# A change to a kernel

A Trainium2 kernel in raw Bass. Each change is traced through the code before it is run; then its result is given, and at the end why.

## The inputs

From the reference program:

~~~python
kernel_name = 'mk_seq_postln_d2_jaxref_r8_1ee4e5'
~~~

The reference program's inputs, by name, type and shape:

~~~text
L0_attn_x: float32 [4, 1024, 128]
L0_attn_W0: float32 [256, 128]
L0_attn_b0: float32 [256]
L0_attn_W1: float32 [256, 128]
L0_attn_b1: float32 [256]
L0_ffn_wg: float32 [8, 128]
L0_ffn_w1: float32 [8, 256, 128]
L0_ffn_w3: float32 [8, 256, 128]
L0_ffn_w2: float32 [8, 128, 256]
L1_attn_Wq: float32 [128, 512]
L1_attn_Wk: float32 [128, 64]
L1_attn_Wv: float32 [128, 64]
L1_attn_Wo: float32 [256, 128]
L1_ffn_gate_w: float32 [8, 128]
L1_ffn_gate_b: float32 [8]
L1_ffn_w1: float32 [8, 128, 256]
L1_ffn_b1: float32 [8, 256]
L1_ffn_w2: float32 [8, 256, 128]
L1_ffn_b2: float32 [8, 128]
~~~

## The kernel

This version passes the check below. Parts that the changes do not touch are left out, as marked.

~~~python
from contextlib import ExitStack
import numpy as np
import concourse.bass as bass
from concourse import mybir
F32 = mybir.dt.float32
F32R = mybir.dt.float32r
ALU = mybir.AluOpType
ACT = mybir.ActivationFunctionType
AX = mybir.AxisListType
P = 128
BATCH = 4
SEQ = 1024
CH = 512
NC = SEQ // CH
NT = SEQ // P
TPC = CH // P
E = 8
HALF = 2
UNITS = NC * E * HALF
LAG = 4
NU, NB, NX = 4, 6, 8
NP = 3
QT = 2
NQ = NT // QT
PAIRS = 5
HEADS, KV, HD = 8, 2, 32
G = HEADS // KV
ROT = HD // 4
RH = ROT // 2
NH = HEADS + KV
QKV = HEADS * HD + 2 * KV * HD
MU = G * TPC * NC
EPS = 1e-5
SCALE = float(HD) ** -0.5
def max_unit(m):
    gc, u = divmod(m, MU)
    g, qc = divmod(gc, NC)
    c, jt = divmod(u, G * TPC)
    return g, jt // TPC, qc * TPC + jt % TPC, c
def summed(k):
    return k // NT * (NT - 1) + k % NT
def unit(n):
    c, eh = divmod(n, E * HALF)
    return c, eh, slice(c * CH, (c + 1) * CH)
def woven(main, side, start, every):
    out, side = [], list(side)
    for n, step in enumerate(main):
        out.append(step)
        if n >= start and (n - start) % every == 0 and side:
            out.append(side.pop(0))
    return out + side
def recurrence_steps():
    out = []
    for k in range(2 * NC):
        out += [("gate", k), ("hidden", k), ("state", k)]
    return out + [("next_x",)] + norm_steps(0) + route_steps(0)
def norm_steps(i):
    out = []
    for c in range(NC):
        out += [("norm_turn", i, c), ("norm_apply", i, c)] + [("norm_back", i, c)] * (i < 3)
    return out
def route_steps(i):
    return [("logits", i), ("choose", i)] + [("weights", i, c) for c in range(NC)]
def first_expert_steps():
    return [("mix0", n) for n in range(UNITS + LAG)]
def second_expert_steps():
    return [("mix1", n) for n in range(UNITS + LAG)]
def project_steps():
    return norm_steps(1) + [("qkv", t) for t in range(NT)] + [("ogate", k) for k in range(KV * NC)]
def head_steps():
    turns = [[("turn_heads", q, n) for n in range(PAIRS)] for q in range(NQ)]
    maxima = [("max", m) for m in range(MU)]
    out = [("stack", 0), ("stack", 1)] + turns[0] + [("stack", 2)] + turns[1] + [("stack", 3)]
    return out + woven(turns[2] + turns[3], maxima[:MU // 2], 0, 1) + maxima[MU // 2:] + [("row", 0)]
def attention_steps():
    out, m = [], MU
    for k in range(KV * NC * NT):
        gc, t = divmod(k, NT)
        for q in range(4):
            if q % 2 == 0:
                out.append(("scores", k, q // 2))
            elif k >= 1 and q == 1:
                out.append(("values", k - 1))
            elif k >= 1:
                out.append(("sum", k - 1))
            for _ in range((2, 1, 2, 1)[q]):
                if gc < KV * NC - 1 and m < MU * (gc + 2):
                    out.append(("max", m))
                    m += 1
        if gc < KV * NC - 1 and t == NT - 2:
            out.append(("row", gc + 1))
        if gc >= 1 and t < 3:
            out.append((("take_out", "denominators", "gated")[t], gc - 1))
    last = KV * NC - 1
    return out + [("values", KV * NC * NT - 1), ("sum", KV * NC * NT - 1), ("take_out", last)]
def join_steps():
    last = KV * NC - 1
    return [("denominators", last), ("gated", last)] + [("project_out", c) for c in range(NC)] \
        + norm_steps(2) + route_steps(1)
def last_norm_steps():
    return norm_steps(3) + [("store", c) for c in range(NC)]
def build_network(nc, d, out):
    ctx = ExitStack()
    place = [nc.sbuf_base]
    def sb(name, shape, dt=F32, at=None):
        size = int(np.prod(shape[1:])) * 4
        if at is None:
            place[0] = (place[0] + 31) // 32 * 32
            at, place[0] = place[0], place[0] + size
        t = nc.alloc_sbuf_tensor_at(name, shape, dt, offset=at)
        where[name] = at
        ends.append(at + size)
        return t
    with ctx:
        where, ends = {}, []
        def sem(name):
            return ctx.enter_context(nc.semaphore(name))
        ps = ctx.enter_context(nc.psum_tensor("ps", [P, 8, CH], F32))
# ... lines 119 to 133 left out
        sin = sb("sin", [P, NT, RH])
        ident = sb("ident", [P, P])
        ones = sb("ones", [P, HD])
        rank = sb("rank", [P, E])
        minus_half = sb("minus_half", [P, TPC])
# ... lines 139 to 143 left out
        xh, xl = {0: xh0, 2: xh2}, {0: xl0, 2: xl2}
        resid = sb("resid", [P, SEQ])
        x_tok = sb("x_tok", [P, NT, P])
        out_tok = sb("out_tok", [P, NT, P])
        g_r = sb("g_r", [P, CH], at=where["out_tok"])
        stats = sb("stats", [P, NT, 6])
        mv = sb("mv", [P, NT, 2])
        var_eps = sb("var_eps", [P, NT])
        rstd = sb("rstd", [P, NT])
        r8 = [sb(f"r8_{i}", [P, NT, E]) for i in range(6)]
        r1 = [sb(f"r1_{i}", [P, NT]) for i in range(6)]
        wstack = sb("wstack", [P, NT, 2 * E], F32R)
        wT = [sb(f"wT{i}", [2 * E, SEQ], F32R) for i in range(2)]
        mpart = sb("mpart", [P, KV, G, NT, NC])
        mneg = sb("mneg", [P, KV * NC, G * TPC])
        mrow = sb("mrow", [G * TPC, KV * NC, P], F32R)
        h_last = sb("h_last", [P, 1])
        gT = sb("gT", [P, KV, SEQ])
        rden = sb("rden", [P, G * TPC])
        val = sb("val", [P, NT, KV * HD])
        qk = sb("qk", [P, NT, NH * HD])
        g_a = sb("g_a", [P, CH], at=where["qk"])
        g_z = sb("g_z", [P, CH], at=where["qk"] + 4 * CH)
        g_s = sb("g_s", [P, CH], at=where["qk"] + 8 * CH)
        hid = sb("hid", [P, SEQ], at=where["qk"] + 12 * CH)
        kT = sb("kT", [3 * HD + 1, KV, SEQ], F32R)
        region = where["kT"]
        qT = sb("qT", [3 * HD + 1, KV * NC, G, CH], F32R)
        stack = sb("stack", [P, 2, QT, NH, 3 * HD], F32R)
        rope = [sb(f"rope{i}", [P, QT, NH, RH]) for i in range(4)]
        prob = [sb(f"prob{n}", [P, G, CH], at=at)
                for n, at in enumerate((where["stack"], where["stack"] + 4 * G * CH, where["xh2"]))]
        psum = [sb(f"psum{n}", [P, 2, CH], at=where[at]) for n, at in enumerate(("xT2", "wT1"))]
        raw = sb("raw", [P, 5, E * 2 * P], at=region)
        e_t = sb("e_t", [P, CH], at=region)
        e_u = sb("e_u", [P, NU, CH], at=region + 4 * CH)
        e_h = sb("e_h", [P, NB, CH], at=region + 4 * CH * (1 + NU))
        e_hh = sb("e_hh", [P, NX, CH], F32R, at=region + 4 * CH * (1 + NU + NB))
        e_hl = sb("e_hl", [P, NX, CH], F32R, at=region + 4 * CH * (1 + NU + NB + NX))
        assert max(ends) <= nc.sbuf_usable_end, (max(ends), nc.sbuf_usable_end)
        RNN, MAXB, OB, SB0 = 4, 0, 2, 5
        DB = (3,) * (KV * NC - 1) + (6,)
        NORM_TURN = {0: 4, 1: 7, 2: 7, 3: 7}
        NORM_BACK = {0: 4, 1: 3, 2: 7}
        ROUTE = {0: 4, 1: 7}
        SPREAD, DOWN, OUTB = 4, 6, 7
        PROJ = (3, 7)
        HEADB = 2
        const_made, vec_const = sem("const_made"), sem("vec_const")
        small_in, raw_in = sem("small_in"), [sem(f"raw_in{n}") for n in range(5)]
        names = [f"norm{i}_{x}" for i in range(4) for x in ("in", "turned", "var", "rstd", "done", "back")]
        names += [f"{x}{i}_made" for i in range(3) for x in ("xh", "xT", "xl")]
        names += [f"route{i}_{x}" for i in range(2) for x in ("mm", "logit", "exp", "weight", "turned", "wT")]
        names += [f"mix{i}_{x}" for i in range(2) for x in ("mm", "act", "h", "hi", "lo", "down")]
        names += """gate_mm gate_made hidden_mm hidden_made gru_state gru_sum vec_step
            hi_made lo_made
            qkv_mm qkv_read rope_done stack_act stack_vec heads_turned headT_made
            ogate_mm ogate_done max_mm max_red max_neg mrow_turned mrow_made mrow_placed
            score_mm prob_made pv_mm pv_read pair_summed third_summed fourth_summed den_mm rden_made
            rden_mm att_made wo_mm out_stored next_in ones_row""".split()
        s = {n: sem(n) for n in names}
        turn_sems = range(s[names[0]].num, s[names[-1]].num + 1)
        assert len(turn_sems) == len(names)
        raws = [("up0", up_w[0]), ("gate_up", gate_up_w), ("down0", down_w[0]),
                ("up1", up_w[1]), ("down1", down_w[1])]
        PAIR_ORDER = (PAIRS - 1,) + tuple(range(PAIRS - 1))
        def headT(pair, q):
            if pair < G * KV // 2:
                g, j = divmod(2 * pair, G)
                c, half = divmod(q, 2)
                return qT[0:3 * HD, g * NC + c, j:j + 2, half * QT * P:(half + 1) * QT * P]
            return kT[0:3 * HD, :, q * QT * P:(q + 1) * QT * P]
        def turn(steps, b=None, nxt=None):
            held = set(x for st in steps for x in (st[0], st[:2]))
            attention, experts0, experts1 = "scores" in held, "mix0" in held, "mix1" in held
            def ordinal(gc):
                return gc - 1 if gc else (KV * NC - 1 if attention else 0)
            def max_ordinal(m):
                return ordinal(m // MU) * MU + m % MU
            with nc.Block() as block:
                @block.tensor
                def _(pe):
                    def mm3(to, w, k, xhi, xlo, start=True, stop=True):
                        cols = slice(k * P, (k + 1) * P)
                        pe.matmul(to, w[:, 0, cols], xhi, start=start, stop=False)
                        pe.matmul(to, w[:, 1, cols], xhi, start=False, stop=False)
                        return pe.matmul(to, w[:, 0, cols], xlo, start=False, stop=stop)
                    def gate(k):
                        layer, c = divmod(k, NC)
                        if k == 0 and not attention:
                            pe.wait_ge(small_in, SMALL)
                            pe.wait_ge(const_made, 4)
                            pe.wait_ge(vec_const, 3)
                        if k >= 1:
                            pe.wait_ge(s["gru_state"], k)
                        x = (x_seq if layer == 0 else hid)[:, c * CH:(c + 1) * CH]
                        pe.matmul(ps[:, RNN], gru_w[:, layer, 0:P], x, start=True, stop=True)\
                          .then_inc(s["gate_mm"], 1)
                    def hidden(k):
                        layer, c = divmod(k, NC)
                        pe.wait_ge(s["gate_made"], k + 1)
                        x = (x_seq if layer == 0 else hid)[:, c * CH:(c + 1) * CH]
                        pe.matmul(ps[:, RNN], gru_w[:, layer, P:2 * P], x, start=True, stop=True)\
                          .then_inc(s["hidden_mm"], 1)
                    def norm_turn(i, c):
# ... lines 249 to 257 left out
                        for t in range(TPC):
                            tok = (c * TPC + t) * P
                            mm = pe.transpose(ps[:, NORM_TURN[i], t * P:(t + 1) * P],
                                              resid[:, tok:tok + P], ident[:])
                        mm.then_inc(s[f"norm{i}_turned"], 1)
                    def norm_back(i, c):
                        pe.wait_ge(s[f"norm{i}_done"], c + 1)
                        if c >= 1:
                            pe.wait_ge(s[f"xT{i}_made"], c)
                        for t in range(TPC):
                            mm = pe.transpose(ps[:, NORM_BACK[i], t * P:(t + 1) * P],
                                              x_tok[:, c * TPC + t], ident[:])
                        mm.then_inc(s[f"norm{i}_back"], 1)
                    def logits(i):
                        x = xT[2 * i]
                        pe.wait_ge(s[f"xT{2 * i}_made"], NC)
                        for t in range(NT):
                            mm = pe.matmul(ps[:, ROUTE[i], t * E:(t + 1) * E], x[:, t * P:(t + 1) * P],
                                           route_w[:, i], start=True, stop=True)
                        mm.then_inc(s[f"route{i}_mm"], 1)
                    def weights(i, c):
                        pe.wait_ge(s[f"route{i}_weight"], 1)
                        if c >= 1:
                            pe.wait_ge(s[f"route{i}_wT"], c)
                        for t in range(TPC):
                            mm = pe.transpose(ps[0:2 * E, ROUTE[i], t * P:(t + 1) * P],
                                              wstack[:, c * TPC + t].bitcast(F32), ident[:])
                        mm.then_inc(s[f"route{i}_turned"], 1)
                    def spread(i, n):
                        c, eh, tok = unit(n)
                        m = n // HALF
                        if m >= 2:
                            pe.wait_ge(s[f"mix{i}_h"], 2 * (m - 1))
                        pe.matmul(ps[:, SPREAD + m % 2], pick[:, eh // HALF:eh // HALF + 1].broadcast_to([2 * E, P]),
                                  wT[i][:, tok], start=True, stop=True)
                    def down(i, n):
# ... lines 294 to 304 left out
                        mm3(ps[:, DOWN], down_w[i], eh, e_hh[:, n % NX], e_hl[:, n % NX],
                            start=i == 0 and eh == 0, stop=eh == E * HALF - 1).then_inc(s[f"mix{i}_down"], 1)
                    def mix0(n):
                        if n == 0:
# ... lines 309 to 312 left out
                        if n == 1 and attention:
                            pe.wait_ge(s["pv_read"], KV * NC)
                        if n < UNITS:
                            c, eh, tok = unit(n)
# ... lines 317 to 340 left out
                    def qkv(t):
                        if t == 0:
                            pe.wait_ge(s["xT1_made"], NC)
                        if t >= 2:
                            pe.wait_ge(s["qkv_read"], t - 1)
                        pe.matmul(ps[:, PROJ[t % 2], 0:QKV], xT[1][:, t * P:(t + 1) * P], qkv_w[:],
                                  start=True, stop=True).then_inc(s["qkv_mm"], 1)
                    def ogate(k):
                        g, c = divmod(k, NC)
                        if k < 2:
                            pe.wait_ge(s["qkv_read"], NT - 1 + k)
                        else:
                            pe.wait_ge(s["ogate_done"], k - 1)
                        pe.matmul(ps[:, PROJ[k % 2]], ogate_w[:, g * P:(g + 1) * P],
                                  xT[1][:, c * CH:(c + 1) * CH], start=True, stop=True).then_inc(s["ogate_mm"], 1)
                    def turn_heads(q, turned):
                        n, pair = q * PAIRS + turned, PAIR_ORDER[turned]
                        if turned == 0:
# ... lines 359 to 364 left out
                        for j in range(2):
                            for t in range(QT):
                                mm = pe.transpose(ps[0:3 * HD, HEADB + n % 4, (j * QT + t) * P:(j * QT + t + 1) * P],
                                                  stack[:, q % 2, t, 2 * pair + j].bitcast(F32), ident[:])
                        mm.then_inc(s["heads_turned"], 1)
                    def max_(m):
                        g, j, t, c = max_unit(m)
                        n = max_ordinal(m)
# ... lines 373 to 376 left out
                        if n >= 2:
                            pe.wait_ge(s["max_red"], n - 1)
                        if m % MU == 0 and ordinal(m // MU) >= 1:
                            pe.wait_ge(s["mrow_made"], ordinal(m // MU))
                        pe.matmul(ps[:, MAXB + m % 2], qT[0:3 * HD, g * NC + t // TPC, j, t % TPC * P:(t % TPC + 1) * P],
                                  kT[0:3 * HD, g, c * CH:(c + 1) * CH], start=True, stop=True)\
                          .then_inc(s["max_mm"], 1)
                    def row(gc):
                        pe.wait_ge(s["max_neg"], ordinal(gc) + 1)
                        pe.transpose(ps[0:G * TPC, MAXB, 0:P], mneg[:, gc], ident[:]).then_inc(s["mrow_turned"], 1)
                    def scores(k, p):
                        gc, t = divmod(k, NT)
                        if t == 0 and p == 0 and gc >= 1:
                            pe.wait_ge(s["mrow_placed"], 16 * (ordinal(gc) + 1))
                        for j in (2 * p, 2 * p + 1):
                            n = k * G + j
                            if n >= 3:
                                pe.wait_ge(s["prob_made"], n - 2)
                            pe.matmul(ps[:, SB0 + n % 3], kT[:, gc // NC, t * P:(t + 1) * P], qT[:, gc, j],
                                      start=True, stop=True).then_inc(s["score_mm"], 1)
                    def values(k):
                        gc, t = divmod(k, NT)
                        g = gc // NC
                        pe.wait_ge(s["prob_made"], G * (k + 1))
                        if t == 0 and gc >= 1:
                            pe.wait_ge(s["pv_read"], gc)
                        for j in range(G):
                            mm = pe.matmul(ps[j * HD:(j + 1) * HD, OB], val[:, t, g * HD:(g + 1) * HD],
                                           prob[k % NP][:, j], start=t == 0, stop=t == NT - 1)
                        mm.then_inc(s["pv_mm"], 1)
                    def denominators(gc):
                        for x in ("pair", "third", "fourth"):
                            pe.wait_ge(s[f"{x}_summed"], (NT - 1) * (gc + 1))
                        if gc >= 1:
                            pe.wait_ge(s["att_made"], gc)
                        for j in range(G):
                            for t in range(TPC):
                                n = j * TPC + t
                                mm = pe.matmul(ps[:, DB[gc], n:n + 1], psum[j // 2][:, j % 2, t * P:(t + 1) * P],
                                               ones[:, 0:1], start=True, stop=True)
                        mm.then_inc(s["den_mm"], 1)
                    def gated(gc):
                        pe.wait_ge(s["rden_made"], gc + 1)
                        for t in range(TPC):
                            for j in range(G):
                                n = j * TPC + t
                                mm = pe.matmul(ps[j * HD:(j + 1) * HD, DB[gc], t * P:(t + 1) * P],
                                               rden[:, n:n + 1].broadcast_to([P, HD]), ident[:], start=True, stop=True)
                        mm.then_inc(s["rden_mm"], 1)
                    def project_out(c):
                        pe.wait_ge(s["att_made"], KV * NC)
                        if c >= 1:
                            pe.wait_ge(s["norm2_in"], c)
                        for g in range(KV):
                            mm = pe.matmul(ps[:, OUTB], out_w[:, g], gT[:, g, c * CH:(c + 1) * CH],
                                           start=g == 0, stop=g == KV - 1)
                        mm.then_inc(s["wo_mm"], 1)
                    own = dict(gate=gate, hidden=hidden, norm_turn=norm_turn, norm_back=norm_back, logits=logits,
                               weights=weights, mix0=mix0, mix1=mix1, qkv=qkv, ogate=ogate, turn_heads=turn_heads,
                               max=max_, row=row, scores=scores, values=values, denominators=denominators,
                               gated=gated, project_out=project_out)
                    for name, *which in steps:
                        if name in own:
                            own[name](*which)
                @block.scalar
                def _(act):
                    def split(n):
                        act.wait_ge(raw_in[n], 16)
                        act.activation(raws[n][1][:, 0], raw[:, n], ACT.Copy).then_inc(s["hi_made"], 1)
                    def gate(k):
                        layer = k // NC
                        act.wait_ge(s["gate_mm"], k + 1)
                        act.activation(g_z[:], ps[:, RNN], ACT.Tanh, scale=0.5, bias=gru_hb[:, layer, 0:1])\
                           .then_inc(s["gate_made"], 1)
                    def hidden(k):
                        layer = k // NC
                        act.wait_ge(s["hidden_mm"], k + 1)
                        act.activation(g_s[:], ps[:, RNN], ACT.Tanh, scale=0.5, bias=gru_hb[:, layer, 1:2])\
                           .then_inc(s["hidden_made"], 1)
                    def norm_back(i, c):
                        tok = slice(c * CH, (c + 1) * CH)
                        act.wait_ge(s[f"norm{i}_back"], c + 1)
                        if i != 1:
                            act.activation(xh[i][:, tok], ps[:, NORM_BACK[i]], ACT.Copy).then_inc(s[f"xh{i}_made"], 1)
                        act.activation(xT[i][:, tok], ps[:, NORM_BACK[i]], ACT.Copy).then_inc(s[f"xT{i}_made"], 1)
                    def choose(i):
                        act.wait_ge(s[f"route{i}_logit"], 1)
                        act.activation(r8[1][:], r8[0][:], ACT.Exp).then_inc(s[f"route{i}_exp"], 1)
                    def weights(i, c):
                        act.wait_ge(s[f"route{i}_turned"], c + 1)
                        act.activation(wT[i][:, c * CH:(c + 1) * CH], ps[0:2 * E, ROUTE[i]], ACT.Copy)\
                           .then_inc(s[f"route{i}_wT"], 1)
                    def hi(i, n):
                        act.wait_ge(s[f"mix{i}_h"], n + 1)
                        if n >= NX:
                            act.wait_ge(s[f"mix{i}_down"], n - NX + 1)
                        act.activation(e_hh[:, n % NX], e_h[:, n % NB], ACT.Copy).then_inc(s[f"mix{i}_hi"], 1)
                    def mix0(n):
                        if n < UNITS:
                            act.wait_ge(s["mix0_mm"], n + 1)
                            if n >= NU:
                                act.wait_ge(s["mix0_h"], n - NU + 1)
                            act.activation(e_u[:, n % NU], ps[:, 2 * (n % 2)], ACT.Silu).then_inc(s["mix0_act"], 1)
                        if 1 <= n <= UNITS:
                            hi(0, n - 1)
                    def mix1(n):
                        if n == 0 and experts0:
                            act.wait_ge(s["mix0_down"], UNITS)
                        if n < UNITS:
                            eh = n % (E * HALF)
                            act.wait_ge(s["mix1_mm"], n + 1)
                            if n >= NU:
                                act.wait_ge(s["mix1_h"], n - NU + 1)
                            act.activation(e_u[:, n % NU], ps[:, n % 3], ACT.Relu, bias=up_b[:, eh:eh + 1])\
                               .then_inc(s["mix1_act"], 1)
                        if 1 <= n <= UNITS:
                            hi(1, n - 1)
                    def qkv(t):
                        act.wait_ge(s["qkv_mm"], t + 1)
                        act.activation(qk[:, t], ps[:, PROJ[t % 2], 0:NH * HD], ACT.Copy)
                        act.activation(val[:, t], ps[:, PROJ[t % 2], NH * HD:QKV], ACT.Copy).then_inc(s["qkv_read"], 1)
                    def ogate(k):
                        g, c = divmod(k, NC)
                        act.wait_ge(s["ogate_mm"], k + 1)
                        act.activation(gT[:, g, c * CH:(c + 1) * CH], ps[:, PROJ[k % 2]], ACT.Silu)\
                           .then_inc(s["ogate_done"], 1)
                    def stack_(q):
                        if q == 0:
                            act.wait_ge(s["mix1_down" if experts1 else "mix0_down"], UNITS)
                        act.wait_ge(s["rope_done"], q + 1)
                        if q >= 2:
                            act.wait_ge(s["heads_turned"], PAIRS * (q - 1))
                        x = qk[:, q * QT:(q + 1) * QT].rearrange("p t (h f) -> p t h f", f=HD)
                        act.activation(stack[:, q % 2, :, :, 0:HD], x, ACT.Copy).then_inc(s["stack_act"], 1)
                        act.activation(stack[:, q % 2, :, 0:HEADS, 2 * HD:3 * HD], x[:, :, 0:HEADS], ACT.Copy)
                        act.activation(stack[:, q % 2, :, HEADS:NH, HD:2 * HD], x[:, :, HEADS:NH], ACT.Copy)\
                           .then_inc(s["stack_act"], 1)
                    def turn_heads(q, turned):
                        n = q * PAIRS + turned
                        act.wait_ge(s["heads_turned"], n + 1)
                        got = ps[0:3 * HD, HEADB + n % 4].rearrange("p (j t) -> p j t", j=2)
                        act.activation(headT(PAIR_ORDER[turned], q), got, ACT.Copy).then_inc(s["headT_made"], 1)
                    def scores(k, p):
                        for j in (2 * p, 2 * p + 1):
                            act.wait_ge(s["score_mm"], k * G + j + 1)
                            if k >= NP:
                                act.wait_ge(s["pv_mm"], k - NP + 1)
                                act.wait_ge(s[("pair_summed", "pair_summed", "third_summed", "fourth_summed")[j]],
                                            summed(k - NP) + ((k - NP) % NT == 0))
                            act.activation(prob[k % NP][:, j], ps[:, SB0 + (k * G + j) % 3], ACT.Exp, scale=SCALE)\
                               .then_inc(s["prob_made"], 1)
                    own = dict(split=split, gate=gate, hidden=hidden, norm_back=norm_back, choose=choose,
                               weights=weights, mix0=mix0, mix1=mix1, qkv=qkv, ogate=ogate, stack=stack_,
                               turn_heads=turn_heads, scores=scores)
                    for name, *which in steps:
                        if name in own:
                            own[name](*which)
                @block.vector
                def _(vec):
                    chain = [0]
                    def then(ins):
                        chain[0] += 1
                        ins.then_inc(s["vec_step"], 1)
                        vec.wait_ge(s["vec_step"], chain[0])
                    def split(n):
                        vec.wait_ge(s["hi_made"], n + 1)
                        w = raws[n][1]
                        vec.tensor_tensor(w[:, 1], raw[:, n], w[:, 0].bitcast(F32), ALU.subtract)\
                           .then_inc(s["lo_made"], 1)
                    def state(k):
                        layer, c = divmod(k, NC)
                        vec.wait_ge(s["gate_made"], k + 1)
                        vec.tensor_scalar(g_a[:], g_z[:], -0.5, 0.5, ALU.mult, ALU.add)
                        vec.wait_ge(s["hidden_made"], k + 1)
                        vec.tensor_scalar(g_r[:], ps[:, RNN], gru_b[:, layer, 1:2], 0.0, ALU.add, ALU.max)
                        then(vec.tensor_scalar(g_s[:], g_s[:], 0.0, 0.5, ALU.min, ALU.mult))
                        then(vec.scalar_tensor_tensor(g_s[:], g_s[:], 0.5, g_r[:], ALU.add, ALU.add))
# ... lines 554 to 564 left out
                    def norm_turn(i, c):
# ... lines 566 to 569 left out
                        for t in ts:
                            last = vec.bn_stats(stats[:, t], tile[t % TPC])
                        then(last)
                        for t in ts:
                            last = vec.bn_aggr(mv[:, t], stats[:, t])
                        then(last)
                        vec.tensor_scalar(var_eps[:, cs], mv[:, cs, 1], EPS, None, ALU.add)\
                           .then_inc(s[f"norm{i}_var"], 1)
                    def norm_apply(i, c):
                        vec.wait_ge(s[f"norm{i}_rstd"], c + 1)
                        tile = [ps[:, NORM_TURN[i], t * P:(t + 1) * P] for t in range(TPC)]
                        to = out_tok if i == 3 else x_tok
                        for t in range(TPC * c, TPC * (c + 1)):
                            last = vec.tensor_scalar(to[:, t], tile[t % TPC], mv[:, t, 0:1], rstd[:, t:t + 1],
                                                     ALU.subtract, ALU.mult)
                        last.then_inc(s[f"norm{i}_done"], 1)
                    def norm_back(i, c):
                        if i == 1:
                            return
                        tok = slice(c * CH, (c + 1) * CH)
                        vec.wait_ge(s[f"xT{i}_made"], c + 1)
                        vec.tensor_tensor(xl[i][:, tok], xT[i][:, tok], xh[i][:, tok].bitcast(F32), ALU.subtract)\
                           .then_inc(s[f"xl{i}_made"], 1)
                    def over(x):
                        return x.rearrange("p (t e) -> p t e", e=1).broadcast_to([P, NT, E])
                    def logits(i):
                        lg, pr, mx = r8[0][:], r8[2][:], r1[0][:]
                        vec.wait_ge(s[f"route{i}_mm"], 1)
                        got = ps[:, ROUTE[i], 0:NT * E].rearrange("p (t e) -> p t e", e=E)
                        if i == 0:
                            then(vec.tensor_copy(pr, got))
                        else:
                            bias = route_b[:].rearrange("p (t e) -> p t e", t=1).broadcast_to([P, NT, E])
                            then(vec.tensor_tensor(pr, got, bias, ALU.add))
                        then(vec.tensor_reduce(mx, pr, AX.X, ALU.max))
                        vec.tensor_tensor(lg, pr, over(mx), ALU.subtract).then_inc(s[f"route{i}_logit"], 1)
# ... lines 606 to 613 left out
                        def first_of(x, m, oh):
                            then(vec.tensor_reduce(m, x, AX.X, ALU.max))
                            then(vec.tensor_tensor(eq, x, over(m), ALU.is_equal))
                            then(vec.tensor_tensor(eq, eq, ranks, ALU.mult))
                            then(vec.tensor_reduce(v, eq, AX.X, ALU.max))
                            then(vec.tensor_tensor(oh, eq, over(v), ALU.is_equal))
# ... lines 620 to 633 left out
                    def add_down(i, n):
                        c, eh, tok = unit(n)
                        if eh == E * HALF - 1:
                            if i == 0 and ("norm_turn", 2) in held:
                                vec.wait_ge(s["norm2_turned"], NC)
                            if i == 1 and ("norm_turn", 1) in held:
                                vec.wait_ge(s["norm1_turned"], NC)
                            vec.wait_ge(s[f"mix{i}_down"], n + 1)
                            vec.tensor_tensor(resid[:, tok], xT[2 * i][:, tok], ps[:, DOWN], ALU.add)\
                               .then_inc(s[f"norm{1 + 2 * i}_in"], 1)
                    def mix0(n):
                        if n < UNITS:
                            vec.wait_ge(s["mix0_act"], n + 1)
                            then(vec.tensor_tensor(e_t[:], e_u[:, n % NU], ps[:, SPREAD + n // HALF % 2], ALU.mult))
                            if n >= NB:
                                vec.wait_ge(s["mix0_lo"], n - NB + 1)
                            vec.tensor_tensor(e_h[:, n % NB], e_t[:], ps[:, 2 * (n % 2) + 1], ALU.mult)\
                               .then_inc(s["mix0_h"], 1)
                            vec.wait_ge(s["mix0_h"], n + 1)
                        if n >= LAG:
                            add_down(0, n - LAG)
                    def mix1(n):
                        if n == 0 and experts0:
                            vec.wait_ge(s["mix0_lo"], UNITS)
                        if n < UNITS:
                            vec.wait_ge(s["mix1_act"], n + 1)
                            if n >= NB:
                                vec.wait_ge(s["mix1_lo"], n - NB + 1)
                            vec.tensor_tensor(e_h[:, n % NB], e_u[:, n % NU], ps[:, SPREAD + n // HALF % 2], ALU.mult)\
                               .then_inc(s["mix1_h"], 1)
                        if n >= LAG:
                            add_down(1, n - LAG)
                    def stack_(q):
# ... lines 667 to 674 left out
                        co, si = (w[:, cs].rearrange("p t (h f) -> p t h f", h=1)
                                  .broadcast_to([P, QT, NH, RH]) for w in (cos, sin))
                        x1c, x2s, x2c, x1s = (r[:] for r in rope)
                        vec.tensor_tensor(x1c, x1, co, ALU.mult)
# ... lines 679 to 689 left out
                        vec.tensor_tensor(to[:, :, ks, 2 * HD:3 * HD], x[:, :, ks], hi[:, :, ks], ALU.subtract)\
                           .then_inc(s["stack_vec"], 1)
                    def max_(m):
                        g, j, t, c = max_unit(m)
                        vec.wait_ge(s["max_mm"], max_ordinal(m) + 1)
                        vec.tensor_reduce(mpart[:, g, j, t, c:c + 1], ps[:, MAXB + m % 2], AX.X, ALU.max)\
                           .then_inc(s["max_red"], 1)
                    def row(gc):
                        n = ordinal(gc)
                        vec.wait_ge(s["max_red"], (n + 1) * MU)
                        vec.tensor_reduce(mneg[:, gc].rearrange("p (j t) -> p j t", j=G),
                                          mpart[:, gc // NC, :, gc % NC * TPC:(gc % NC + 1) * TPC],
                                          AX.X, ALU.max, negate=True).then_inc(s["max_neg"], 1)
                        vec.wait_ge(s["mrow_turned"], n + 1)
                        vec.tensor_copy(mrow[:, gc], ps[0:G * TPC, MAXB, 0:P]).then_inc(s["mrow_made"], 1)
                    def sum_(k):
                        gc, t = divmod(k, NT)
                        if t == 0:
                            return
                        vec.wait_ge(s["prob_made"], G * (k + 1))
                        if t == 1 and gc >= 1:
                            vec.wait_ge(s["den_mm"], gc)
                        if t >= 2:
                            vec.wait_ge(s["fourth_summed"], summed(k) - 1)
                        to = psum[1][:, 1]
                        vec.tensor_tensor(to, to if t >= 2 else prob[(k - 1) % NP][:, 3], prob[k % NP][:, 3], ALU.add)\
                           .then_inc(s["fourth_summed"], 1)
                    def take_out(gc):
                        g, c = divmod(gc, NC)
                        to = gT[:, g, c * CH:(c + 1) * CH]
                        vec.wait_ge(s["pv_mm"], NT * (gc + 1))
                        vec.tensor_tensor(to, to, ps[:, OB], ALU.mult).then_inc(s["pv_read"], 1)
                    def denominators(gc):
                        vec.wait_ge(s["den_mm"], gc + 1)
                        vec.reciprocal(rden[:], ps[:, DB[gc], 0:G * TPC]).then_inc(s["rden_made"], 1)
                    def gated(gc):
                        g, c = divmod(gc, NC)
                        to = gT[:, g, c * CH:(c + 1) * CH]
                        vec.wait_ge(s["rden_mm"], gc + 1)
                        vec.wait_ge(s["pv_read"], gc + 1)
                        vec.tensor_tensor(to, to, ps[:, DB[gc]], ALU.mult).then_inc(s["att_made"], 1)
                    def project_out(c):
                        tok = slice(c * CH, (c + 1) * CH)
                        vec.wait_ge(s["wo_mm"], c + 1)
                        vec.tensor_tensor(resid[:, tok], xT[1][:, tok], ps[:, OUTB], ALU.add)\
                           .then_inc(s["norm2_in"], 1)
                    own = dict(split=split, state=state, norm_turn=norm_turn, norm_apply=norm_apply,
                               norm_back=norm_back, logits=logits, choose=choose, mix0=mix0, mix1=mix1, stack=stack_,
                               max=max_, row=row, sum=sum_, take_out=take_out, denominators=denominators,
                               gated=gated, project_out=project_out)
                    for name, *which in steps:
                        if name in own:
                            own[name](*which)
                @block.gpsimd
                def _(pool):
                    def norm_turn(i, c):
                        cs = slice(TPC * c, TPC * (c + 1))
                        pool.wait_ge(s[f"norm{i}_var"], c + 1)
                        pool.tensor_tensor(rstd[:, cs], var_eps[:, cs], minus_half[:], ALU.pow)\
                            .then_inc(s[f"norm{i}_rstd"], 1)
                    def sum_(k):
                        gc, t = divmod(k, NT)
                        if t == 0:
                            return
                        if t == 1 and gc >= 1:
                            pool.wait_ge(s["den_mm"], gc)
                        for name, heads, to in (("pair", slice(0, 2), psum[0][:]), ("third", slice(2, 3), psum[1][:, 0:1])):
                            pool.wait_ge(s["prob_made"], G * k + heads.stop)
                            if t >= 2:
                                pool.wait_ge(s[f"{name}_summed"], summed(k) - 1)
                            pool.tensor_tensor(to, to if t >= 2 else prob[(k - 1) % NP][:, heads],
                                               prob[k % NP][:, heads], ALU.add).then_inc(s[f"{name}_summed"], 1)
                    def lo(i, n):
                        pool.wait_ge(s[f"mix{i}_hi"], n + 1)
                        if n >= NX:
                            pool.wait_ge(s[f"mix{i}_down"], n - NX + 1)
                        pool.tensor_tensor(e_hl[:, n % NX], e_h[:, n % NB], e_hh[:, n % NX].bitcast(F32),
                                           ALU.subtract).then_inc(s[f"mix{i}_lo"], 1)
                    def mix0(n):
                        if 1 <= n <= UNITS:
                            lo(0, n - 1)
                    def mix1(n):
                        if n == 1 and experts0:
                            pool.wait_ge(s["mix0_down"], UNITS)
                        if 1 <= n <= UNITS:
                            lo(1, n - 1)
                    def stack_(q):
                        if q == 0:
                            pool.wait_ge(s["mix1_down" if experts1 else "mix0_down"], UNITS)
                            pool.wait_ge(s["norm1_rstd"], NC)
                            pool.memset(kT[3 * HD:3 * HD + 1].bitcast(F32), 1.0).then_inc(s["ones_row"], 1)
                            pool.wait_ge(s["ones_row"], 1)
                    own = dict(norm_turn=norm_turn, mix0=mix0, mix1=mix1, stack=stack_, sum=sum_)
                    for name, *which in steps:
                        if name in own:
                            own[name](*which)
                @block.sync
                def _(sp):
                    def next_x():
                        sp.wait_ge(s["norm0_in"], NC)
                        sp.dma_start(x_seq[:], d["xT"][nxt]).then_inc(s["next_in"], 16)
                    def row(gc):
                        sp.wait_ge(s["mrow_made"], ordinal(gc) + 1)
                        sp.dma_start(qT[3 * HD:3 * HD + 1, gc].bitcast(F32), mrow[:, gc].bitcast(F32))\
                          .then_inc(s["mrow_placed"], 16)
                    def store(c):
                        sp.wait_ge(s["norm3_done"], c + 1)
                        sp.dma_start(out[b, c], out_tok[:, c * TPC:(c + 1) * TPC]).then_inc(s["out_stored"], 16)
# ... lines 798 to 807 left out
        def clear():
            with nc.Block() as block:
                @block.sync
                def _(sp):
                    sp.sem_clear(turn_sems)
# ... lines 813 to 816 left out
        SMALL = 16 * len(small)
        with nc.Block() as block:
            @block.sync
            def _(sp):
                for to, of in small:
                    sp.dma_start(to, of).then_inc(small_in, 16)
                for n in range(0, len(raws)):
                    sp.dma_start(raw[:, n], d[raws[n][0]]).then_inc(raw_in[n], 16)
            @block.vector
            def _(vec):
                vec.memset(ones[:], 1.0)
                vec.memset(minus_half[:], -0.5)
                for e in range(E):
                    last = vec.memset(rank[:, e:e + 1], float(E - e))
                last.then_inc(vec_const, 1)
                vec.wait_ge(const_made, 4)
                vec.tensor_copy(pick[:], pick_f[:]).then_inc(vec_const, 1)
                vec.wait_ge(small_in, SMALL)
                vec.tensor_scalar(gru_hb[:], gru_b[:], 0.5, None, ALU.mult)
                vec.tensor_scalar(gru_w[:, 1], gru_w[:, 1], 0.5, None, ALU.mult).then_inc(vec_const, 1)
            @block.gpsimd
            def _(pool):
                pool.memset(ident[:], 0.0).then_inc(const_made, 1)
                pool.memset(pick_f[:], 0.0).then_inc(const_made, 1)
                pool.wait_ge(const_made, 2)
                pool.affine_select(out=ident[:], in_=ident[:], compare_op=ALU.not_equal, fill=1.0,
                                   base=0, pattern=[[-1, P]], channel_multiplier=1)
                pool.affine_select(out=pick_f[:], in_=pick_f[:], compare_op=ALU.not_equal, fill=1.0,
                                   base=0, pattern=[[-1, E]], channel_multiplier=1).then_inc(const_made, 1)
                pool.wait_ge(const_made, 3)
                pool.affine_select(out=pick_f[:], in_=pick_f[:], compare_op=ALU.not_equal, fill=1.0,
                                   base=-E, pattern=[[-1, E]], channel_multiplier=1).then_inc(const_made, 1)
        splits = [("split", n) for n in range(len(raws))]
        side = woven(recurrence_steps(), splits, 2, 2)
        turn(side + first_expert_steps() + project_steps() + head_steps(), nxt=1)
        clear()
        beside_c = woven(attention_steps(), recurrence_steps(), 24, 8)
        beside_d = woven(first_expert_steps(), join_steps(), 0, 2)
        beside_e = woven(second_expert_steps(), project_steps(), 0, 2)
        beside_h = woven(head_steps(), last_norm_steps(), 3, 3)
        with nc.Fori(0, BATCH - 1) as b:
            turn(beside_c + beside_d + beside_e + beside_h, b=b, nxt=(b + 2) % BATCH)
            clear()
        turn(attention_steps() + join_steps() + second_expert_steps() + last_norm_steps(), b=BATCH - 1)
def rotary_table():
    inv = (1.0 / np.float32(10000.0) ** (np.arange(0, ROT, 2, dtype=np.float32) / np.float32(ROT)))
    freqs = np.arange(SEQ, dtype=np.float32)[:, None] * inv.astype(np.float32)[None, :]
    split = lambda a: np.ascontiguousarray(a.astype(np.float32).reshape(NT, P, RH).transpose(1, 0, 2))
    return split(np.cos(freqs)), split(np.sin(freqs))
def lay_out(a):
    t = np.ascontiguousarray
    cos, sin = rotary_table()
    by_partition = lambda w: t(w.reshape(-1, HALF, P, P).transpose(2, 0, 1, 3).reshape(P, -1))
    wq, wk, wv = a["L1_attn_Wq"], a["L1_attn_Wk"], a["L1_attn_Wv"]
    return {
        "xT": t(a["L0_attn_x"].transpose(0, 2, 1)),
        "gru_w": t(np.stack([a["L0_attn_W0"].T, a["L0_attn_W1"].T], 1)),
# ... lines 874 to 889 left out
def kernel(**inputs):
    import concourse.bacc as _bacc
    from concourse.bass_utils import run_bass_kernel_spmd as _run
    arrays = lay_out({k: np.asarray(v) for k, v in inputs.items()})
    nc = _bacc.Bacc("TRN2", target_bir_lowering=False, num_devices=1, dynamic_dma_scratch_size=1024)
    ins = {k: nc.dram_tensor(f"in_{k}", v.shape, mybir.dt.from_np(v.dtype), kind="ExternalInput").ap()
           for k, v in arrays.items()}
    out = nc.dram_tensor("out", (BATCH, SEQ, P), F32, kind="ExternalOutput").ap()
    build_network(nc, ins, out.rearrange("b (c t p) f -> b c p t f", c=NC, t=TPC))
    r = _run(nc, [{f"in_{k}": v for k, v in arrays.items()}], core_ids=[0])
    return r.results[0]["out"]
~~~

## The check

Each version is built for the chip and then run in the instruction-level simulator with its race detector on. The run must end, and the outputs must be finite and agree with the reference within bounds. A version can fail by a data race, a semaphore race, a deadlock, NaN or inf, wrong values, a read of memory that it has not written, or a refusal by the build. The simulator fills memory that was never written with NaN and refuses most reads of bytes that still belong to an earlier tile.

## Change 1, to the kernel above

~~~diff
--- before.py
+++ after.py
@@ -89,13 +89,13 @@
                     m += 1
         if gc < KV * NC - 1 and t == NT - 2:
             out.append(("row", gc + 1))
-        if gc >= 1 and t < 3:
-            out.append((("take_out", "denominators", "gated")[t], gc - 1))
+        if gc >= 1 and t < 4:
+            out.append((("take_out", "denominators", "invert", "gated")[t], gc - 1))
     last = KV * NC - 1
     return out + [("values", KV * NC * NT - 1), ("sum", KV * NC * NT - 1), ("take_out", last)]
 def join_steps():
     last = KV * NC - 1
-    return [("denominators", last), ("gated", last)] + [("project_out", c) for c in range(NC)] \
+    return [("denominators", last), ("invert", last), ("gated", last)] + [("project_out", c) for c in range(NC)] \
         + norm_steps(2) + route_steps(1)
 def last_norm_steps():
     return norm_steps(3) + [("store", c) for c in range(NC)]
@@ -159,7 +159,8 @@
         mrow = sb("mrow", [G * TPC, KV * NC, P], F32R)
         h_last = sb("h_last", [P, 1])
         gT = sb("gT", [P, KV, SEQ])
-        rden = sb("rden", [P, G * TPC])
+        rden = sb("rden", [P, TPC, G])
+        dsum = sb("dsum", [P, CH])
         val = sb("val", [P, NT, KV * HD])
         qk = sb("qk", [P, NT, NH * HD])
         g_a = sb("g_a", [P, CH], at=where["qk"])
@@ -199,7 +200,7 @@
             hi_made lo_made
             qkv_mm qkv_read rope_done stack_act stack_vec heads_turned headT_made
             ogate_mm ogate_done max_mm max_red max_neg mrow_turned mrow_made mrow_placed
-            score_mm prob_made pv_mm pv_read pair_summed third_summed fourth_summed den_mm rden_made
+            score_mm prob_made pv_mm pv_read pair_summed third_summed fourth_summed den_mm den_read den_turned rden_made
             rden_mm att_made wo_mm out_stored next_in ones_row""".split()
         s = {n: sem(n) for n in names}
         turn_sems = range(s[names[0]].num, s[names[-1]].num + 1)
@@ -410,18 +411,20 @@
                         if gc >= 1:
                             pe.wait_ge(s["att_made"], gc)
                         for j in range(G):
-                            for t in range(TPC):
-                                n = j * TPC + t
-                                mm = pe.matmul(ps[:, DB[gc], n:n + 1], psum[j // 2][:, j % 2, t * P:(t + 1) * P],
-                                               ones[:, 0:1], start=True, stop=True)
+                            mm = pe.matmul(ps[j * HD:(j + 1) * HD, DB[gc]], ones[:], psum[j // 2][:, j % 2],
+                                           start=True, stop=True)
                         mm.then_inc(s["den_mm"], 1)
+                    def invert(gc):
+                        pe.wait_ge(s["den_read"], gc + 1)
+                        for t in range(TPC):
+                            mm = pe.transpose(ps[:, DB[gc], t * P:(t + 1) * P], dsum[:, t * P:(t + 1) * P], ident[:])
+                        mm.then_inc(s["den_turned"], 1)
                     def gated(gc):
                         pe.wait_ge(s["rden_made"], gc + 1)
                         for t in range(TPC):
                             for j in range(G):
-                                n = j * TPC + t
                                 mm = pe.matmul(ps[j * HD:(j + 1) * HD, DB[gc], t * P:(t + 1) * P],
-                                               rden[:, n:n + 1].broadcast_to([P, HD]), ident[:], start=True, stop=True)
+                                               rden[:, t, j:j + 1].broadcast_to([P, HD]), ident[:], start=True, stop=True)
                         mm.then_inc(s["rden_mm"], 1)
                     def project_out(c):
                         pe.wait_ge(s["att_made"], KV * NC)
@@ -434,7 +437,7 @@
                     own = dict(gate=gate, hidden=hidden, norm_turn=norm_turn, norm_back=norm_back, logits=logits,
                                weights=weights, mix0=mix0, mix1=mix1, qkv=qkv, ogate=ogate, turn_heads=turn_heads,
                                max=max_, row=row, scores=scores, values=values, denominators=denominators,
-                               gated=gated, project_out=project_out)
+                               invert=invert, gated=gated, project_out=project_out)
                     for name, *which in steps:
                         if name in own:
                             own[name](*which)
@@ -525,9 +528,14 @@
                                             summed(k - NP) + ((k - NP) % NT == 0))
                             act.activation(prob[k % NP][:, j], ps[:, SB0 + (k * G + j) % 3], ACT.Exp, scale=SCALE)\
                                .then_inc(s["prob_made"], 1)
+                    def denominators(gc):
+                        act.wait_ge(s["den_mm"], gc + 1)
+                        if gc >= 1:
+                            act.wait_ge(s["den_turned"], gc)
+                        act.activation(dsum[:], ps[:, DB[gc]], ACT.Copy).then_inc(s["den_read"], 1)
                     own = dict(split=split, gate=gate, hidden=hidden, norm_back=norm_back, choose=choose,
                                weights=weights, mix0=mix0, mix1=mix1, qkv=qkv, ogate=ogate, stack=stack_,
-                               turn_heads=turn_heads, scores=scores)
+                               turn_heads=turn_heads, scores=scores, denominators=denominators)
                     for name, *which in steps:
                         if name in own:
                             own[name](*which)
@@ -719,9 +727,10 @@
                         to = gT[:, g, c * CH:(c + 1) * CH]
                         vec.wait_ge(s["pv_mm"], NT * (gc + 1))
                         vec.tensor_tensor(to, to, ps[:, OB], ALU.mult).then_inc(s["pv_read"], 1)
-                    def denominators(gc):
-                        vec.wait_ge(s["den_mm"], gc + 1)
-                        vec.reciprocal(rden[:], ps[:, DB[gc], 0:G * TPC]).then_inc(s["rden_made"], 1)
+                    def invert(gc):
+                        vec.wait_ge(s["den_turned"], gc + 1)
+                        one_of_head = ps[:, DB[gc]].rearrange("p (t j f) -> p t j f", t=TPC, j=G)[:, :, :, 0]
+                        vec.reciprocal(rden[:], one_of_head).then_inc(s["rden_made"], 1)
                     def gated(gc):
                         g, c = divmod(gc, NC)
                         to = gT[:, g, c * CH:(c + 1) * CH]
@@ -735,7 +744,7 @@
                            .then_inc(s["norm2_in"], 1)
                     own = dict(split=split, state=state, norm_turn=norm_turn, norm_apply=norm_apply,
                                norm_back=norm_back, logits=logits, choose=choose, mix0=mix0, mix1=mix1, stack=stack_,
-                               max=max_, row=row, sum=sum_, take_out=take_out, denominators=denominators,
+                               max=max_, row=row, sum=sum_, take_out=take_out, invert=invert,
                                gated=gated, project_out=project_out)
                     for name, *which in steps:
                         if name in own:
~~~

### Trace

1. The diff, in order.
- `attention_steps`: the tail of step group gc-1 goes from three entries (t 0..2) to four (t 0..3), with `invert` between `denominators` and `gated`.
- `join_steps`: `("invert", last)` is inserted, so the list grows by one and `gated` moves from index 1 to index 2.
- Buffers: `rden` becomes `[P, TPC, G]`; `dsum` `[P, CH]` is new.
- Semaphores: `den_read` and `den_turned` are added inside the list.
- PE: `denominators` now makes four matmuls into partitions 32j..32j+31 of bank `DB[gc]`; `invert` transposes `dsum` back into that bank; `gated` indexes `rden[:, t, j]`.
- ACT: new `denominators`, copying the bank to `dsum`.
- DVE: `denominators` is replaced by `invert`, the reciprocal of a strided view.

2. Values. `ones[:]` is [128, 32] and `psum[j // 2][:, j % 2]` is [128, 512], so the output is [32, 512] at partition 32j: every row of head j holds the column sums over keys. After the copy, `dsum[32j+f, token]` is the denominator. Transposing t's 128 columns gives `ps[token, t*128 + 32j + f]`. The view splits 512 into t=4, j=4, f=32 and takes f=0, which matches `rden[:, t, j]`. The `gated` product with the identity gives 1/den at partitions 32j. `ones` is written by the opening vector memset. The values agree with the old ones.

3. Operand legality. Each output is 512 fp32, exactly one bank. Output starts 0/32/64/96 are legal column tiles. ACT and DVE may read PSUM; `dsum` is SBUF and is read by PE. The four matmuls have start=True in different quadrants, so no group clears another's bits, and nothing accumulates.

4. Is `dsum` safe from reuse? ACT(gc) waits `den_mm >= gc+1` and, for gc>=1, `den_turned >= gc`, so the previous transposes have finished. PE `invert` waits `den_read >= gc+1`, which both supplies `dsum` and protects the bank before the transposes overwrite it. DVE waits `den_turned >= gc+1`. The old `rden` is overwritten at gc>=1 only after PE `denominators(gc)` waited `att_made >= gc`, and that follows `rden_mm >= gc`. Closed.

5. Order inside attention, gc=1 (k=8..). At t=1, PE issues `denominators(0)` after its scores and ACT then waits `den_mm >= 1`. PE needs sums up to 7, which the pool and vector reach at `sum(7)`, issued in t=0. Their next step, `sum(9)`, waits `den_mm >= 1`, issued by PE at t=1. At t=2 PE `invert(0)` needs ACT's copy from t=1; at t=3 `gated(0)` needs DVE's reciprocal from t=2. Each producer stands earlier on its own queue. Bank 3 serves gc 0..2 and belongs to nothing else there: RNN is 4, MAXB 0/1, OB 2, scores 5/6/7. No cycle.

6. The last group, gc=3, uses bank 6: `DB = (3,) * 3 + (6,)`. Score 127 also used bank 6 (5 + 127 % 3), but `denominators(3)` waits for all sums, so its Exp is done. Closed on the entry side. Who uses bank 6 next? `DOWN = 6`.

7. The loop turn holds `beside_d = woven(first_expert_steps(), join_steps(), 0, 2)`. A side entry follows each even main step.
- Before: mix0(0), denominators(3), mix0(1), mix0(2), gated(3), mix0(3), mix0(4), project_out(0).
- After: mix0(0), denominators(3), mix0(1), mix0(2), invert(3), mix0(3), mix0(4), gated(3), mix0(5), mix0(6), project_out(0).

8. What does mix0(4) do with bank 6? `LAG = 4`; DVE's printed code runs `add_down(0, n - LAG)` for n >= LAG, and `first_expert_steps` runs UNITS + LAG trips, so the PE side is built to issue `down(0, 0)` at mix0(4). Its printed matmul writes `ps[:, DOWN]` with start=True for eh == 0. The PE body of `mix0` and the head of `down` are partly left out, so the exact wait is not visible.

9. Which wait must guard that write? In the passing order DVE `gated(3)` reads bank 6 and raises `att_made` to 4. The first down product needs only unit 0's h, hi and lo; DVE makes that h in its mix0(0), before `gated`, so the mix semaphores do not order the down write after the gated read. Since the old version passes the race detector, a wait that covers DVE `gated(3)`'s read, most likely `att_made >= 4`, must stand between PE `gated(3)` and the write. It cannot stand in mix0(0), since `denominators(3)` comes after that. It belongs to mix0(3), mix0(4) or `down(0, 0)`.

10. With that wait under the new order: PE sits in mix0(3) or mix0(4) until `att_made` is 4. The fourth increment comes from DVE `gated(3)`, which waits `rden_mm >= 4`. That comes from PE `gated(3)`, which stands behind mix0(4) on the same PE queue. PE waits on itself. DVE stops at `gated(3)` or earlier and ACT on `mix0_mm`. Nothing else increments `att_made`.

11. If no such wait existed: `down(0, 0)` would put a partial sum in bank 6, and PE `gated(3)` would then overwrite it with start=True, spoiling the down accumulation; the down write would also be unordered with DVE's reciprocal read of bank 6. The change fails under either reading.

12. Remaining places. In the first turn there is no attention, hence no join. In the final turn join and second experts are sequential: `gated(3)` precedes mix1(0). Two semaphores more keep `turn_sems` contiguous by the assert. `dsum` costs 2048 bytes a partition; the total cannot be formed, since allocations are left out.

13. Weighing. The arithmetic and local handshakes hold. The longer join list moves `gated(3)` past the first down product on bank 6, on every schedule of the first loop trip. The needed guard turns this into a PE self-wait; a race or wrong values is the alternative only if the guard is absent. An SBUF refusal stays a small possibility. The forecast is a deadlock.

Verdict before the run: it deadlocks (chance of passing: 5 in 100).

### Result

The version deadlocked.

~~~text
DeadlockException: Deadlock detected!
simulate(): machine quiescent with 9 timeline(s) still parked — deadlock:
  Core 0: PE waits for DVE, DVE waits for PE.
  The program has branches, so an instruction said to be still to come may never run.
  Core 0: PE is stuck at I-2685 (EventSemaphore, just before kernel.py:229): att_made (Sem201) is 3 and must be >= 4. DVE I-4867 (TensorTensor, kernel.py:739) adds 1 on each pass of its loop, and DVE is stuck in that loop at I-5156; 7 more instructions would add to it.
  Core 0: DVE is stuck at I-5156 (EventSemaphore, just before kernel.py:739): rden_mm (Sem200) is 3 and must be >= 4. PE I-2172 (Matmult, kernel.py:426) adds 1 on each pass of its loop, and PE is stuck in that loop at I-2685; 7 more instructions would add to it.
  Core 0: PL is stuck at I-5872 (TensorTensor, kernel.py:775): mix0_hi (Sem156) is 4 and must be >= 5. ACT I-4215 (Activation, kernel.py:476) adds 1 on each pass of its loop, and ACT is stuck in that loop at I-4230; 31 more instructions would add to it.
  Core 0: SP is stuck at I-8767 (FusedRegOps, just before kernel.py:806): norm3_done (Sem130) is 0 and must be >= 1. DVE I-5582 (TensorScalarPtr, kernel.py:591) would add 1, but comes 283 instructions after I-5156, where DVE is stuck; 3 more instructions would add to it.
  Core 0: ACT is stuck at I-4230 (EventSemaphore, just before k
~~~

## Trying a fix

Step 10 found it: PE stands at `att_made` >= 4 while DVE `gated(3)` waits for `rden_mm` >= 4. `gated(3)` must regain its place after `mix0(2)`. Ending `attention_steps` with `denominators` restores that order, keeps all three steps, and leaves the bank 6 guard alone.

~~~diff
--- before.py
+++ after.py
@@ -93,8 +93,9 @@
             out.append((("take_out", "denominators", "invert", "gated")[t], gc - 1))
     last = KV * NC - 1
-    return out + [("values", KV * NC * NT - 1), ("sum", KV * NC * NT - 1), ("take_out", last)]
+    return out + [("values", KV * NC * NT - 1), ("sum", KV * NC * NT - 1), ("take_out", last),
+                  ("denominators", last)]
 def join_steps():
     last = KV * NC - 1
-    return [("denominators", last), ("invert", last), ("gated", last)] + [("project_out", c) for c in range(NC)] \
+    return [("invert", last), ("gated", last)] + [("project_out", c) for c in range(NC)] \
         + norm_steps(2) + route_steps(1)
 def last_norm_steps():
~~~

The loop order becomes denominators(3), mix0(0), invert(3), mix0(1), mix0(2), gated(3), so `rden_mm` reaches 4 before the down guard. The sums and `gated(2)` precede denominators(3) on their queues, and the recurrence steps are already woven in before it. The last turn keeps its order. A left-out wait at the head of `mix0`, or a race or wrong value hidden by the deadlock, remains possible but unlikely. Chance of passing: 90 in 100.

The patched version passed the check.

The run confirms that the order invert(3) after mix0(0), gated(3) after mix0(2) ends the cycle, with the rest of the change intact; it was not run on a chip. The patch cures the fault. Among the orders it adds: in the loop turn PE now waits for the last sums in denominators(3) before it issues mix0(0). Whether a left-out wait at the head of `mix0` already held it that long is not visible. The forecast's down guard rests on left-out lines, and the order holds wherever it stands from mix0(3) on.

## Why change 1 failed

The deciding rule comes from the code and the message: an engine cannot wait on a result that its own later instruction must start. Before the change the join had two entries ahead of `project_out`, so the stride of 2 put gated(3) after mix0(2), ahead of the first down product, and that placement alone kept the guard satisfiable. The guard itself most likely stands at `down(0, 0)`, in left-out lines. A chip's PE queue would block on the same semaphore and hang too (not run).

The trace in hindsight. The forecast was right, by the real cause. Steps 7 to 10 decided it, and they hold: the weave recounted, bank 6 shared by `DB[3]` and `DOWN`, and the guard inferred from the passing order. Steps 8 and 9 rested on left-out lines of `down` and `mix0`; the message confirms a wait for `att_made` 4, and `mix0_hi` at 4 places it in mix0(4), after unit 4's products. Step 11's alternative, no guard, is ruled out. The patched version keeps the new copy, transpose and reciprocal unchanged, so the values of step 2 and the handshakes of steps 4 and 5 hold in the simulator.

To carry over. When a step is added to a list woven at a fixed stride into another, recount where every later entry lands, and check for each engine whether a wait now stands ahead of that same engine's instruction that leads to its increment.
